# The last group's weight preparation and partition crossing, split per pair of samples, with its semaphores and engine schedule

A Trainium2 kernel in raw Bass, reviewed for correctness before it was run.

## The reference

~~~python
import numpy as np
import jax
import jax.numpy as jnp
def _softmax(x, axis=-1):
    return jax.nn.softmax(x, axis=axis)
def _gelu(x):
    return jax.nn.gelu(x, approximate=True)
def _silu(x):
    return jax.nn.silu(x)
def _sigmoid(x):
    return jax.nn.sigmoid(x)
def _layernorm(x, axis=-1, eps=1e-05):
    m = jnp.mean(x, axis=axis, keepdims=True)
    v = jnp.var(x, axis=axis, keepdims=True)
    return (x - m) / jnp.sqrt(v + eps)
def _scatter_add(tgt, idx, src, axis=0):
    return tgt.at[idx].add(src)
def _segment_sum(src, seg, n):
    return jax.ops.segment_sum(src, seg, n)
kernel_name = 'mk_cond_resid_d1_seqx_r4_586c96'
def setup_inputs(seed: int=0):
    np.random.seed(seed)
    _w = jnp.asarray
    def _rec_inputs():
        import jax
        import jax.numpy as jnp
        _rk = jax.random.key(seed)
        x = -0.0003929 + 0.9999 * jax.random.normal(jax.random.fold_in(_rk, 1), (128, 64, 1024), jnp.float32)
        _lenS = 64 - jax.random.randint(jax.random.fold_in(_rk, 7), (128,), 0, max(1, 64 // 4) + 1, jnp.int32)
        _lenS2 = 64 - jax.random.randint(jax.random.fold_in(_rk, 8), (128,), 0, max(1, 64 // 4) + 1, jnp.int32)
        cond_512 = 0.00782532 + 1.00527 * jax.random.normal(jax.random.fold_in(_rk, 11), (128, 128), jnp.float32)
        return (x, cond_512)
    x, cond_512 = _rec_inputs()
    def _L0_cond_setup():
        import jax, jax.numpy as jnp
        from jax import lax
        import numpy as np
        CIN, COUT, K, STYLE_DIM = (64, 64, 3, 128)
        N_LAYERS = 4
        TYPES = ('same', 'upsample', 'same', 'downsample')
        SCALE = 1.0 / float(np.sqrt(CIN * K ** 2))
        EPS = 1e-08
        _BK = np.array([1.0, 3.0, 3.0, 1.0], dtype=np.float32)
        BLUR_K = _BK / _BK.sum()
        def _blur(x, kern, pad):
            B, C, _ = x.shape
            xp = jnp.pad(x, ((0, 0), (0, 0), (pad[0], pad[1])))
            w = jnp.broadcast_to(kern.astype(x.dtype)[None, None, :], (C, 1, kern.shape[0]))
            return lax.conv_general_dilated(xp, w, (1,), 'VALID', feature_group_count=C, dimension_numbers=('NCH', 'OIH', 'NCH'))
        def _conv_same(x, w):
            p = (K - 1) // 2
            return lax.conv_general_dilated(x[None], w, (1,), [(p, p)], dimension_numbers=('NCH', 'OIH', 'NCH'))[0]
        def _conv_down(x, w):
            return lax.conv_general_dilated(x[None], w, (2,), 'VALID', dimension_numbers=('NCH', 'OIH', 'NCH'))[0]
        def _conv_up(x, w_t):
            return lax.conv_transpose(x[None], w_t, (2,), 'VALID', dimension_numbers=('NCH', 'IOH', 'NCH'), transpose_kernel=True)[0]
        def _layer(x, style, w, b, mw, mb, typ):
            s = style @ mw.T + mb
            weight = SCALE * w * s[:, None, :, None]
            demod = lax.rsqrt(jnp.sum(weight * weight, axis=(2, 3)) + EPS)
            weight = weight * demod[:, :, None, None]
            blur_k = jnp.asarray(BLUR_K)
            if typ == 'same':
                out = jax.vmap(_conv_same)(x, weight) + b[None, :, None]
            elif typ == 'upsample':
                out = jax.vmap(_conv_up)(x, weight.transpose(0, 2, 1, 3)) + b[None, :, None]
                out = _blur(out, 2.0 * blur_k, (1, 1))
            elif typ == 'downsample':
                xb = _blur(x, blur_k, (2, 2))
                out = jax.vmap(_conv_down)(xb, weight) + b[None, :, None]
            else:
                raise NotImplementedError(typ)
            return out
        key = jax.random.key(seed)
        ks = jax.random.split(key, 6)
        B, L = (16, 1024)
        return {'x': jax.random.normal(ks[0], (B, CIN, L), dtype=jnp.float32), 'style': jax.random.normal(ks[1], (B, STYLE_DIM), dtype=jnp.float32), 'weights': jax.random.normal(ks[2], (N_LAYERS, COUT, CIN, K), dtype=jnp.float32), 'biases': jax.random.normal(ks[3], (N_LAYERS, COUT), dtype=jnp.float32) * 0.1, 'mod_w': jax.random.normal(ks[4], (N_LAYERS, CIN, STYLE_DIM), dtype=jnp.float32) / np.sqrt(STYLE_DIM), 'mod_b': 1.0 + 0.1 * jax.random.normal(ks[5], (N_LAYERS, CIN), dtype=jnp.float32)}
    _L0_cond_all = _L0_cond_setup()
    _L0_cond_in = {k: v for k, v in _L0_cond_all.items() if k in ('weights', 'biases', 'mod_w', 'mod_b')}
    del _L0_cond_all
    return {'x': x, 'cond_512': cond_512, 'L0_cond_weights': _L0_cond_in['weights'], 'L0_cond_biases': _L0_cond_in['biases'], 'L0_cond_mod_w': _L0_cond_in['mod_w'], 'L0_cond_mod_b': _L0_cond_in['mod_b']}
def reference(x, cond_512, L0_cond_weights, L0_cond_biases, L0_cond_mod_w, L0_cond_mod_b):
    import jax
    import jax.numpy as jnp
    def _L0_cond_ref(x, style, weights, biases, mod_w, mod_b):
        import jax, jax.numpy as jnp
        from jax import lax
        import numpy as np
        CIN, COUT, K, STYLE_DIM = (64, 64, 3, 128)
        N_LAYERS = 4
        TYPES = ('same', 'upsample', 'same', 'downsample')
        SCALE = 1.0 / float(np.sqrt(CIN * K ** 2))
        EPS = 1e-08
        _BK = np.array([1.0, 3.0, 3.0, 1.0], dtype=np.float32)
        BLUR_K = _BK / _BK.sum()
        def _blur(x, kern, pad):
            B, C, _ = x.shape
            xp = jnp.pad(x, ((0, 0), (0, 0), (pad[0], pad[1])))
            w = jnp.broadcast_to(kern.astype(x.dtype)[None, None, :], (C, 1, kern.shape[0]))
            return lax.conv_general_dilated(xp, w, (1,), 'VALID', feature_group_count=C, dimension_numbers=('NCH', 'OIH', 'NCH'))
        def _conv_same(x, w):
            p = (K - 1) // 2
            return lax.conv_general_dilated(x[None], w, (1,), [(p, p)], dimension_numbers=('NCH', 'OIH', 'NCH'))[0]
        def _conv_down(x, w):
            return lax.conv_general_dilated(x[None], w, (2,), 'VALID', dimension_numbers=('NCH', 'OIH', 'NCH'))[0]
        def _conv_up(x, w_t):
            return lax.conv_transpose(x[None], w_t, (2,), 'VALID', dimension_numbers=('NCH', 'IOH', 'NCH'), transpose_kernel=True)[0]
        def _layer(x, style, w, b, mw, mb, typ):
            s = style @ mw.T + mb
            weight = SCALE * w * s[:, None, :, None]
            demod = lax.rsqrt(jnp.sum(weight * weight, axis=(2, 3)) + EPS)
            weight = weight * demod[:, :, None, None]
            blur_k = jnp.asarray(BLUR_K)
            if typ == 'same':
                out = jax.vmap(_conv_same)(x, weight) + b[None, :, None]
            elif typ == 'upsample':
                out = jax.vmap(_conv_up)(x, weight.transpose(0, 2, 1, 3)) + b[None, :, None]
                out = _blur(out, 2.0 * blur_k, (1, 1))
            elif typ == 'downsample':
                xb = _blur(x, blur_k, (2, 2))
                out = jax.vmap(_conv_down)(xb, weight) + b[None, :, None]
            else:
                raise NotImplementedError(typ)
            return out
        out = x
        for i, typ in enumerate(TYPES):
            out = _layer(out, style, weights[i], biases[i], mod_w[i], mod_b[i], typ)
        return out
    x = x + _L0_cond_ref(x, cond_512, L0_cond_weights, L0_cond_biases, L0_cond_mod_w, L0_cond_mod_b)
    return x
_drawn_inputs = setup_inputs
def setup_inputs(seed=0):
    import zlib
    import numpy as np
    out = dict(_drawn_inputs(seed))
    spreads = {}
    factors = {}
    for name, (base, spread) in spreads.items():
        noise = np.random.default_rng([zlib.crc32(name.encode()), seed]).standard_normal(out[name].shape)
        drawn = base * np.exp(spread * noise) if base else spread * noise
        out[name] = jnp.asarray(drawn.astype(out[name].dtype))
    for name, factor in factors.items():
        out[name] = (out[name] * factor).astype(out[name].dtype)
    return out
~~~

## The kernel before

This version passed the check below.

Parts that the change does not touch are left out, as marked.

~~~python
from contextlib import ExitStack
import concourse.bass as bass
from concourse import mybir
ALU = mybir.AluOpType
ACT = mybir.ActivationFunctionType
F32 = mybir.dt.float32
F32R = mybir.dt.float32r
B = 128
C = 64
NG = 4
NGR = B // NG
NC = NG * C
Q = 2
NQ = B // Q
H = 256
XW = H + 2
EC = 32
XR = 3
XH = 3
TR = 2
YR = 2
NP = 4
NX = 9
JUNK = 20
EPS = 1e-8 * (C * 9)
PROLOGUE = [(0, 0), (0, 1), (0, 2), (0, 3), (0, 4), (0, 5), (0, 6), (1, 0), (1, 1)]
FIRST = [[(1, 2), (1, 3)], [(1, 4), (1, 5), (1, 6)], [(2, 0), (2, 1)], [(2, 2), (2, 3), (3, 0), (3, 1)]]
SLOTS = [[(1, 4), (1, 5), (1, 6)], [(2, 2)], [(2, 3)], [(3, 0), (3, 1)]]
S0, W0, W1, S2, W2, W3, W4 = range(7)
PARTS = [slice(S0, W1 + 1), slice(S2, W3 + 1)]
# ... lines 31 to 34 left out
ORDER = PROLOGUE + [x for b in range(B) for x in units_of(b)]
PLACE = {x: n for n, x in enumerate(ORDER)}
def build(nc, xin, xe, cw, a2, b1, q3, ed, wt2, wt, m2, m301, eye, out, oute):
    with ExitStack() as ctx:
        def sb(name, shape, dt=F32):
            return ctx.enter_context(nc.sbuf_tensor(name, shape, dt))
        def sem(name):
            return ctx.enter_context(nc.semaphore(name))
        X = sb("X", [128, XR, Q, 4, XW])
        xh = sb("xh", [128, XH, Q, 3, XW], F32R)
        xl = sb("xl", [128, XH, Q, 3, XW], F32R)
        T = sb("T", [128, TR, Q, 2, H])
        Wf = sb("Wf", [128, 2, 7, 128])
        W = sb("W", [128, 2, 7, 2, 2, 2, 128], F32R)
        M = sb("M", [128, 2, 2, 128], F32R)
# ... lines 50 to 56 left out
        ID = sb("ID", [128, 2, 128])
# ... lines 58 to 66 left out
        E = sb("E", [128, 4, 3, 128])
        MS = sb("MS", [128, 2 * 128 + 8])
        EYE = sb("EYE", [128, 128])
        S = sb("S", [128, 4, B])
        DD = sb("DD", [128, 4, B])
        RR = sb("RR", [128, 4, B])
# ... lines 73 to 82 left out
        XE = sb("XE", [128, B, 8])
        EP = sb("EP", [128, B, 3])
        ZE = sb("ZE", [128, EC, 7])
        Y = sb("Y", [128, EC, 12])
        U = sb("U", [128, EC, 10])
        HH = sb("HH", [128, EC, 10])
# ... lines 89 to 93 left out
        WT = Tw[0:64, 0:768].rearrange("p (l t m) -> p l t m", l=4, t=3)
        A2f = Tw[:, 768:1280]
        Cf = Tw[:, 1280:1792].rearrange("p (d m) -> p d m", d=4)
        SQ = X[0:64, XR - 1].rearrange("p q e k -> p (q e k)")[:, 0:1536].rearrange("p (l t m) -> p l t m", l=4, t=3)
        M301 = flat3(Wf, 0, 384)
        eyes = [EYE[:]] + [flat3(Wf, a, a + 128) for a in (384, 512, 640)]
        ST = MS[:, 128:256]
        BB = MS[:, 256:264].rearrange("p (k l) -> p k l", k=2)
        b1w = flat(b1s, 0, 4 * C).rearrange("p (s c) -> p s c", s=4)
        B1hw, B1lw = (t[:].rearrange("p a v b -> p (a v b)") for t in (B1h, B1l))
        XS = flat(b1s, 0, 8 * EC).rearrange("p (b n) -> p b n", n=8)
        XB = flat(b1s, 8 * EC, 15 * EC).rearrange("p (b n) -> p b n", n=7)
        Y2 = flat(RR, 0, 10 * EC).rearrange("p (b n) -> p b n", n=10)
        def psum(name):
            return ctx.enter_context(nc.psum_tensor(name, [128, 512], F32))
        pg = [psum(f"pg{i}") for i in range(NP)]
        pe_ = psum("pe")
        py = [psum(f"py{i}") for i in range(YR)]
        ps = psum("ps")
        pm = ps[:, 0:H]
        RP = pe_[:, 128:512].rearrange("p (l b) -> p l b", l=3)
        kp = pe_[0:64, 128:256]
        scales = {2: pg[3][:, 0:128], 3: pg[2][:, 0:128], 0: ps[:, 0:128], 1: ps[:, 128:256]}
        s_in = {n: sem("i_" + n) for n in ("m2", "m301", "wt2", "wt", "q3", "a2", "cw", "b1", "ed", "xe", "eye")}
        s_x = [sem(f"x{i}") for i in range(XR)]
        s_st = [sem(f"st{i}") for i in range(TR)]
        s_w = [sem("w0"), sem("w1")]
        s_w0, s_w1 = sem("w00"), sem("w01")
        s_h0, s_l0, s_sa = sem("h0"), sem("l0"), sem("sa")
        s_xh, s_xl = sem("xh"), sem("xl")
        s_s, s_cd = sem("s"), sem("cd")
        s_a, s_ae, s_p, s_y, s_eo = (sem(n) for n in ("a", "ae", "p", "y", "eo"))
        s_c, s_ce = sem("c"), sem("ce")
        s_q3f, s_q3h, s_q3l = sem("q3f"), sem("q3h"), sem("q3l")
        s_q2h, s_q2l, s_gh, s_gl, s_wh, s_wl = (sem(n) for n in ("q2h", "q2l", "gh", "gl", "wh", "wl"))
        s_id = sem("id")
        s_e, s_ed = sem("e"), sem("ed")
        s_a2, s_cl, s_b1d = sem("a2l"), sem("cl"), sem("b1d")
        s_pp, s_ch, s_eps, s_ms, s_sq, s_ss, s_rr, s_sc, s_k0, s_b1, s_j, s_ey, s_vh, s_vl, s_k = (
            sem(n) for n in ("pp", "ch", "eps", "ms", "sq", "ss", "rr", "sc", "k0", "b1", "j", "ey", "vh", "vl", "k"))
        PP_S2, PP_E2, PP_S3, PP_S01, PP_B1, PP_E01, PP_E3, PP_K1, PP_K2, PP_K3 = range(1, 11)
        SC_S3, SC_D32, SC_D21, SC_D, SC_K2, SC_K3, SC_CV = range(1, 8)
        K_A2, K_B1, K_C, K_K1 = 1, 2, 3, 4
        AT = {2: 0, 0: 1, 1: 2, 3: 3}
        L = {0: 0, 1: 1, 3: 2, 2: 3}
        r32 = lambda ap: ap.bitcast(F32)
        def bc(ap, n):
            return ap.unsqueeze(2).to_broadcast([ap.shape[0], ap.shape[1], n])
        def bc2(ap, n):
            return ap.rearrange("p (a b) -> p a b", a=2).unsqueeze(2).to_broadcast([ap.shape[0], 2, n * C, 2])
        def split_mm(eng, o, wh_, wl_, rh, rl, first, last, onto=False):
            eng.matmul(o, wh_, rh, start=first, stop=False, skip_group_check=onto)
            eng.matmul(o, wh_, rl, start=False, stop=False, skip_group_check=onto)
            return eng.matmul(o, wl_, rh, start=False, stop=last, skip_group_check=onto)
        def lone_mm(eng, o, wh_, wl_, r, first, last):
            eng.matmul(o, wh_, r, start=first, stop=False)
            return eng.matmul(o, wl_, r, start=False, stop=last)
        def lone_low(eng, h, f):
            return eng.tensor_tensor(h, f, r32(h), ALU.subtract)
        gs = lambda ap, g: ap[:, g * NG:(g + 1) * NG]
        bank = lambda ap, v: ap[:, 0:256 * v].rearrange("p (a v m) -> p a v m", a=2, v=v)
        cols = lambda ap: ap.rearrange("p a (m b) -> p a m b", b=2) if len(ap.shape) == 3 else ap.rearrange(
            "p a v (m b) -> p a (v m) b", b=2)
        cnt = lambda g, u: PLACE[g, u] + 1
        q3b = lambda: q3s[:].rearrange("p v o -> p (v o)").unsqueeze(2).to_broadcast([128, 2 * C, 2])
        q3d = lambda g, a: D32[:, g * NG + 2 * a:g * NG + 2 * a + 2].unsqueeze(1).to_broadcast([128, 2 * C, 2])
        taps_of = lambda g, t, k: W[:, g % 2, PARTS[k], t, :, 0].rearrange("p v a m -> p a v m")
        lo, hi = slice(0, 64), slice(64, 128)
        two = lambda ap: ap.rearrange("p (l b) -> p l b", l=2)
        crossed = lambda g: 16 * (NX * (g // 2 + 1) - (3 if g == NGR - 1 else 0))
        block = ctx.enter_context(nc.Block())
        @block.sync
        def _(sp):
            for n, dst, src in (("m2", MS[:], m2),
                                ("m301", M301, m301),
                                ("q3", q3s[:], q3.rearrange("p (k o) -> p k o", k=2)),
                                ("b1", b1w, b1.rearrange("p (s c) -> p s c", s=4)),
                                ("a2", A2f, a2)):
                sp.dma_start(dst, src).then_inc(s_in[n], 16)
            def load(n):
                if n == XR - 1:
                    sp.wait_ge(s_pp, PP_E3)
# ... lines 176 to 179 left out
            def store(n):
                sp.wait_ge(s_y, Q * (n + 1))
                sp.dma_start(out[n * Q:(n + 1) * Q].rearrange("b p e k -> p b e k"), T[:, n % TR]
                             ).then_inc(s_st[n % TR], 16)
            def cross(g, k):
                w = r32(W[:, g % 2])
                sp.wait_ge(s_wh, 3 * g + k + 1)
                sp.wait_ge(s_wl, 3 * g + k + 1)
                a = slice(0 if g else 1, 2)
                if k == 0:
                    sp.dma_start(w[hi, S0:W1 + 1, :, a, 1], w[lo, S0:W1 + 1, :, a, 0]).then_inc(s_w[g % 2], 16)
                    sp.dma_start(w[lo, S0, :, a, 1], w[hi, W0, :, a, 0]).then_inc(s_w[g % 2], 16)
                    sp.dma_start(w[lo, W1, :, a, 1], w[hi, W0, :, a, 0]).then_inc(s_w[g % 2], 16)
                elif k == 1:
                    sp.dma_start(w[hi, S2:W3 + 1, :, a, 1], w[lo, S2:W3 + 1, :, a, 0]).then_inc(s_w[g % 2], 16)
                    sp.dma_start(w[lo, W2, :, a, 1], w[hi, W1, :, a, 0]).then_inc(s_w[g % 2], 16)
                    sp.dma_start(w[lo, W3:W4 + 1, :, a, 1], w[hi, W2:W3 + 1, :, a, 0]).then_inc(s_w[g % 2], 16)
                else:
                    sp.dma_start(w[lo, W4, :, a, 0], r32(M[lo, :, a])).then_inc(s_w[g % 2], 16)
                    sp.dma_start(w[hi, W4, :, a, 1], r32(M[lo, :, a])).then_inc(s_w[g % 2], 16)
                    sp.dma_start(w[lo, S2, :, a, 1], r32(M[hi, :, a])).then_inc(s_w[g % 2], 16)
            load(0)
            for n, dst, src in (("cw", Cf, cw.rearrange("p (d m) -> p d m", d=4)),
                                ("ed", E[:], ed.rearrange("p (l t m) -> p l t m", l=4, t=3))):
                sp.dma_start(dst, src).then_inc(s_in[n], 16)
            sp.wait_ge(s_k0, K_B1)
            for p in (lo, hi):
                sp.dma_start(r32(B1dh[p, :]), r32(B1hw[lo, 2 * C:11 * C])).then_inc(s_b1d, 16)
            sp.wait_ge(s_b1, 1)
            for p in (lo, hi):
                sp.dma_start(r32(B1dl[p, :]), r32(B1lw[lo, 2 * C:11 * C])).then_inc(s_b1d, 16)
            load(1)
            load(2)
            sp.dma_start(XE[:], xe).then_inc(s_in["xe"], 16)
            w = r32(W[:, 0])
            sp.wait_ge(s_h0, 1)
            sp.wait_ge(s_l0, 1)
            sp.dma_start(w[hi, S0:W1 + 1, :, 0, 1], w[lo, S0:W1 + 1, :, 0, 0]).then_inc(s_w0, 16)
            sp.dma_start(w[lo, S0, :, 0, 1], w[hi, W0, :, 0, 0]).then_inc(s_w0, 16)
            sp.dma_start(w[lo, W1, :, 0, 1], w[hi, W0, :, 0, 0]).then_inc(s_w1, 16)
            for k in range(3):
                cross(0, k)
            for g in range(NGR):
                n = NG // Q * g
                if n + XR < NQ:
                    load(n + XR)
                last = g + 2 == NGR
                if last:
                    cross(g + 1, 0)
                if n:
                    store(n - 1)
                if last:
                    cross(g + 1, 1)
                elif g + 1 < NGR:
                    for k in range(3):
                        cross(g + 1, k)
                if n + 1 + XR < NQ:
                    load(n + 1 + XR)
                store(n)
            sp.wait_ge(s_ed, 5 * (B // EC))
            sp.dma_start(oute, EP[:]).then_inc(s_eo, 16)
            n = NQ - 1
            for q in range(Q):
                sp.wait_ge(s_y, Q * n + q + 1)
                sp.dma_start(out[n * Q + q], T[:, n % TR, q]).then_inc(s_st[n % TR], 16)
            for i in range(TR):
                sp.wait_ge(s_st[i], 16 * (len(range(i, NQ, TR)) + (Q - 1 if i == n % TR else 0)))
            sp.wait_ge(s_eo, 16)
        @block.tensor
        def _(pe):
            def taps(b, o, e, js, onto=False):
                g, i = divmod(b, NG)
                n, q = divmod(b, Q)
                for k, (j, start, stop) in enumerate(js):
                    w = [W[:, g % 2, j, t, i // 2].rearrange("p r (o b) -> p (r o) b", b=2)[:, :, i % 2]
                         for t in range(2)]
                    m = split_mm(pe, o, w[0], w[1], xh[:, n % XH, q, e, k:k + H], xl[:, n % XH, q, e, k:k + H], start, stop, onto)
                return m
            def conv_shared(b):
                g, i = divmod(b, NG)
                n, q = divmod(b, Q)
                if b == 0:
                    pe.wait_ge(s_h0, 2)
                    pe.wait_ge(s_l0, 2)
                    pe.wait_ge(s_w0, 16 * 2)
                    pe.wait_ge(s_vh, 2)
                    pe.wait_ge(s_vl, 2)
                elif i == 0 or b == Q:
                    pe.wait_ge(s_wh, 3 * g + 2)
                    pe.wait_ge(s_wl, 3 * g + 2)
                    pe.wait_ge(s_w[g % 2], crossed(g))
                if b == B - NG:
                    pe.wait_ge(s_vh, 3)
                    pe.wait_ge(s_vl, 3)
                if q == 0:
                    pe.wait_ge(s_xh, n + 1)
                    pe.wait_ge(s_xl, n + 1)
                if b:
                    pe.wait_ge(s_ae, b)
                taps(b, pm, XO, ((S0, True, False), (S2, False, False), (W4, False, True))).then_inc(s_a, 1)
            def conv_rest(b):
                pe.wait_ge(s_ae, b + 1)
                if b == 0:
                    pe.wait_ge(s_w1, 16)
                o = py[b % YR]
                taps(b, o[:, H:2 * H], XO1, ((W1, False, False), (W3, False, True)), True)
                taps(b, o[:, 0:H], XE0, ((W0, False, False), (W2, False, False), (W4, False, True)), True).then_inc(s_p, 1)
            def unit(g, u):
                n = PLACE[g, u]
                o = [bank(pg[n % NP], 1)[:, :, 0]] if u in (1, 6) else [bank(pg[n % NP], 2)[:, :, v] for v in range(2)]
                if n >= NP:
                    h, v = ORDER[n - NP]
                    if v < 2:
                        pe.wait_ge(s_q2l, 2 * h + v + 1)
                    elif v < 4:
                        pe.wait_ge(s_gl, 3 * h + 2 * v - 3)
                    else:
                        pe.wait_ge(s_ce, n - NP + 1)
                def a_(p, d):
                    return [t[:, 256 * p + 128 * d:256 * p + 128 * d + 128] for t in (A2h, A2l)]
                def b_(o, v, p, first, last):
                    if p < 2:
                        w = [t[:, 2 * v - p + 1].rearrange("p r i -> p (r i)") for t in (B1h, B1l)]
                        return split_mm(pe, o, *w, Q2h[:, :, p], Q2l[:, :, p], first, last)
                    w = [t[:, (0, 4 * C, 7 * C)[v - 1]:(2 * C, 6 * C, 9 * C)[v - 1]] for t in (B1dh, B1dl)]
                    return lone_mm(pe, o, *w, Q2h[:, :, 2], first, last)
                def c_(o, v, p, first, last):
                    d = v - p
                    if p < 3:
# ... lines 309 to 454 left out
        def _(act):
            act.dma_start(WT[:, 0], wt2.rearrange("p (t m) -> p t m", t=3)).then_inc(s_in["wt2"], 16)
            act.dma_start(WT[:, 1:4], wt.rearrange("p (l t m) -> p l t m", l=3, t=3)).then_inc(s_in["wt"], 16)
            act.dma_start(EYE[:], eye).then_inc(s_in["eye"], 16)
            def x_high(n):
                act.wait_ge(s_x[n % XR], 16 * (n // XR + 1))
                act.wait_ge(s_s, n + 1)
                if n >= XH:
                    act.wait_ge(s_p, Q * (n - XH + 1))
                act.copy(xh[:, n % XH], X[:, n % XR, :, 1:4]).then_inc(s_xh, 1)
            def shared_copy(b):
                act.wait_ge(s_a, b + 1)
                if b >= YR:
# ... lines 468 to 470 left out
            def result(b):
                n, q = divmod(b, Q)
                act.wait_ge(s_p, b + 1)
                if q == 0 and n >= TR:
                    act.wait_ge(s_st[n % TR], 16 * (n // TR))
# ... lines 476 to 484 left out
            def q3_high(g):
                act.wait_ge(s_q3f, g + 1)
                if g:
                    act.wait_ge(s_c, cnt(g - 1, 1))
                act.copy(Q3h[:], Q3f[:]).then_inc(s_q3h, 1)
            def high(g, u):
                act.wait_ge(s_ce, cnt(g, u))
                k = 1 if u == 1 else 2
                src = bank(pg[PLACE[g, u] % NP], k)
                if u < 2:
                    if g:
                        act.wait_ge(s_c, cnt(g - 1, 3))
                    act.copy(Q2h[:, :, 2 * u:2 * u + k], src).then_inc(s_q2h, 1)
                else:
                    if g:
                        act.wait_ge(s_c, cnt(g - 1, 6))
                    act.copy(Gh[:, :, 2 * u - 4:2 * u - 2], src).then_inc(s_gh, 1)
            def w_high(g, k):
                if k < 2:
                    act.wait_ge(s_cd, 2 * g + k + 1)
                    if g >= 2:
                        act.wait_ge(s_p, NG * (g - 1))
                    act.copy(taps_of(g, 0, k), Wf[:, :, PARTS[k]]).then_inc(s_wh, 1)
                else:
                    act.wait_ge(s_ce, cnt(g, 6))
                    if g:
                        act.wait_ge(s_w[(g - 1) % 2], crossed(g - 1))
                    act.copy(M[:, 0], Wf[:, :, W4]).then_inc(s_wh, 1)
            def pair_high(a, k):
                s_ = (s_wh if a else s_h0)
                if k < 2:
                    act.wait_ge(s_cd, k + 1)
                    act.copy(W[:, 0, PARTS[k], 0, a, 0], Wf[:, a, PARTS[k]]).then_inc(s_, 1)
                else:
                    act.wait_ge(s_ce, cnt(0, 6))
                    act.copy(M[:, 0, a], Wf[:, a, W4]).then_inc(s_, 1)
            def square(a, e):
                return act.activation(SQ[:, a:e].rearrange("p l t (d m) -> p (l t) d m", d=2),
                                      WT[:, a:e].rearrange("p l t m -> p (l t) m").unsqueeze(2).to_broadcast(
                                          [64, 3 * (e - a), 2, C]), ACT.Square).then_inc(s_sq, 1)
            def root(r, e):
                return act.activation(r, e, ACT.Abs_reciprocal_sqrt, bias=eps[:, 0:1]).then_inc(s_rr, 1)
            act.wait_ge(s_eps, 1)
            act.activation(RR[:, 0, 0:1], eps[:], ACT.Abs_reciprocal_sqrt)
            act.wait_ge(s_in["wt2"], 16)
            square(0, 1)
            act.wait_ge(s_in["m2"], 16)
            act.wait_ge(s_pp, PP_S2)
            act.activation(tmp[0:64, L[2]], scales[2][0:64], ACT.Square, bias=BB[0:64, 1, 2:3]).then_inc(s_ss, 1)
# ... lines 534 to 537 left out
            act.wait_ge(s_in["a2"], 16)
            act.copy(A2h[:], A2f).then_inc(s_k0, 1)
            act.wait_ge(s_in["q3"], 16)
            act.wait_ge(s_sc, SC_D32)
            for i in range(NG):
                m = act.mul(Q3h[:, i // 2].rearrange("p v (o b) -> p v o b", b=2)[:, :, :, i % 2], q3s[:], D32[:, i:i + 1])
            m.then_inc(s_q3h, 1)
            act.wait_ge(s_pp, PP_S01)
            for l in (2, 1):
                act.activation(S[:, l], scales[l], ACT.Identity, bias=BB[:, 1, l:l + 1]).then_inc(s_sa, 1)
            act.wait_ge(s_pp, PP_B1)
            act.wait_ge(s_ms, 1)
# ... lines 550 to 555 left out
            act.wait_ge(s_in["cw"], 16)
            act.copy(Ch[:], Cf).then_inc(s_k0, 1)
            high(0, 0)
            high(0, 1)
            act.wait_ge(s_pp, PP_E01)
            root(RR[:, 0:2], two(py[1][:, 0:256]))
            act.activation(S[:, 0], scales[0], ACT.Identity, bias=BB[:, 1, 0:1]).then_inc(s_sa, 1)
            act.wait_ge(s_pp, PP_E3)
            root(RR[:, 2], py[0][:, 0:128])
# ... lines 565 to 575 left out
            m = act.copy(W[lo, 0, W3:W4 + 1, 0, 0, 1], Wf[hi, 0, W2:W3 + 1])
            m.then_inc(s_vh, 1)
            for p, d, r, q in ((lo, W4, 0, lo), (hi, W4, 1, lo), (lo, S2, 1, hi)):
                m = act.copy(W[p, 0, d, 0, 0, r], Wf[q, 0, W4])
            m.then_inc(s_vh, 1)
            for k in range(3):
                pair_high(1, k)
# ... lines 583 to 591 left out
            result(0)
            w_high(1, 0)
            result(1)
            shared_copy(2)
            w_high(1, 1)
            w_high(1, 2)
            high(2, 0)
            high(2, 1)
            q3_full(3)
            q3_high(3)
            shared_copy(3)
            x_high(2)
            high(2, 2)
            high(2, 3)
            high(3, 0)
            high(3, 1)
            q3_full(4)
            for b in range(NG, B):
                g, i = divmod(b, NG)
                result(b - 2)
                n = b // Q + 1
                if b % Q == 0 and n < NQ:
                    x_high(n)
                last = g + 2 == NGR
                if last:
                    shared_copy(b)
                for x in units_of(b):
                    if x[1] == 4:
                        w_high(x[0], 0)
                    elif x[1] < 4:
                        high(*x)
                if not last:
                    shared_copy(b)
                for x in units_of(b):
                    if x[1] == 4:
                        w_high(x[0], 1)
                        w_high(x[0], 2)
                        if last:
                            for p, d, r, q in ((lo, W4, 0, lo), (hi, W4, 1, lo), (lo, S2, 1, hi)):
                                m = act.copy(W[p, (g + 1) % 2, d, 0, :, r], Wf[q, :, W4])
                            m.then_inc(s_vh, 1)
                if i == 1 and g + 3 < NGR:
                    q3_high(g + 3)
                if i == 3 and g + 4 < NGR:
                    q3_full(g + 4)
            result(B - 2)
            result(B - 1)
        @block.gpsimd
        def _(pool):
            pool.memset(eps[:], EPS).then_inc(s_eps, 1)
            for t in (B1hw, B1lw):
                pool.memset(r32(t[:, 0:C]), 0.0)
                m = pool.memset(r32(t[:, 11 * C:12 * C]), 0.0)
            m.then_inc(s_ms, 1)
            for d in range(2):
                pool.memset(r32(W[lo, d, W0, :, :, 1]), 0.0)
            for r in range(XR - 1):
                pool.memset(X[:, r, :, 3, XW - 1:XW], 0.0)
# ... lines 650 to 664 left out
            def q3_low(g):
                pool.wait_ge(s_q3h, g + 1)
                pool.tensor_tensor(Q3l[:], Q3f[:, :, 0], r32(Q3h[:, :, 0]), ALU.subtract).then_inc(s_q3l, 1)
                pool.wait_ge(s_q3l, 2 * g + 1)
                lone_low(pool, Q3h[hi, :, 1], Q3f[hi, :, 1]).then_inc(s_q3l, 1)
                pool.wait_ge(s_q3l, 2 * g + 2)
            def identity(g):
# ... lines 672 to 675 left out
            def columns(n):
# ... lines 677 to 680 left out
                pool.tensor_tensor(x[:, :, 3, 0:XW - 1], x[:, :, 0, 1:XW], x[:, :, 1, 0:XW - 1], ALU.subtract)
                pool.tensor_tensor(x[:, :, 2], x[:, :, 0], x[:, :, 1], ALU.subtract).then_inc(s_s, 1)
            def x_low(n):
                pool.wait_ge(s_xh, n + 1)
                pool.tensor_tensor(xl[:, n % XH], X[:, n % XR, :, 1:4], r32(xh[:, n % XH]), ALU.subtract).then_inc(s_xl, 1)
            pool.wait_ge(s_sc, SC_D21)
            columns(0)
            pool.wait_ge(s_k0, K_C)
            pool.tensor_tensor(Cl[:], Cf, r32(Ch[:]), ALU.subtract).then_inc(s_cl, 1)
            q3_full(1)
            pool.wait_ge(s_k, 1)
# ... lines 692 to 694 left out
            q3_low(1)
            pool.wait_ge(s_vl, 2)
            pool.wait_ge(s_c, cnt(1, 1))
            columns(1)
            q3_full(2)
            identity(1)
            x_low(1)
            q3_low(2)
            for b in range(B):
                g, i = divmod(b, NG)
                n = b // Q + 2
                if b % Q == 0 and XR - 1 <= n < NQ:
                    columns(n)
                if i == 1 and g + 3 < NGR:
                    q3_low(g + 3)
                if i == 3 and g + 2 < NGR:
                    identity(g + 2)
        @block.vector
        def _(dve):
            chain = [0]
            def link(ins):
                chain[0] += 1
                ins.then_inc(s_ch, 1)
                dve.wait_ge(s_ch, chain[0])
            def reached(ins):
                ins.then_inc(s_sc, 1)
            tt = dve.tensor_tensor
            bias = lambda l: BB[:, 0, l:l + 1]
            def x_low(n):
                dve.wait_ge(s_xh, n + 1)
                tt(xl[:, n % XH], X[:, n % XR, :, 1:4], r32(xh[:, n % XH]), ALU.subtract).then_inc(s_xl, 1)
            def full(g, u):
                n = PLACE[g, u]
                dve.wait_ge(s_c, n + 1)
                k = 1 if u in (1, 6) else 2
                src = cols(bank(pg[n % NP], k))
                if u < 2:
# ... lines 732 to 734 left out
                elif u < 6:
                    if g:
                        dve.wait_ge(s_wh, 3 * g)
                        dve.wait_ge(s_wl, 3 * g)
                    v = slice(W0, W1 + 1) if u == 4 else slice(W2, W3 + 1)
                    m = tt(cols(Wf[:, :, v]), src, bc2(gs(S[:, 0], g), k), ALU.mult)
# ... lines 741 to 746 left out
                else:
                    dve.wait_ge(s_cd, 2 * g + 2)
                    m = tt(cols(Wf[lo, :, W4:W4 + 1]), cols(bank(pg[n % NP], 1)[lo]), bc2(gs(S[lo, 0], g), k), ALU.mult)
                m.then_inc(s_ce, 1)
            def low(g, u):
                k = 1 if u == 1 else 2
                src = bank(pg[PLACE[g, u] % NP], k)
                if u == 0:
                    dve.wait_ge(s_q2h, 2 * g + 1)
                    tt(Q2l[:], src, r32(Q2h[:, :, 0:2]), ALU.subtract).then_inc(s_q2l, 1)
                elif u == 1:
                    dve.wait_ge(s_q2h, 2 * g + 2)
                    lone_low(dve, Q2h[hi, :, 2], src[hi, :, 0]).then_inc(s_q2l, 1)
                elif u == 2:
                    dve.wait_ge(s_gh, 2 * g + 1)
                    tt(Gl[:, :, 0:2], src, r32(Gh[:, :, 0:2]), ALU.subtract).then_inc(s_gl, 1)
                else:
                    dve.wait_ge(s_gh, 2 * g + 2)
                    tt(Gl[:, :, 2], src[:, :, 0], r32(Gh[:, :, 2]), ALU.subtract).then_inc(s_gl, 1)
                    lone_low(dve, Gh[hi, :, 3], src[hi, :, 1]).then_inc(s_gl, 1)
            def w_sum(g, k):
                if k == 0:
                    dve.wait_ge(s_ce, cnt(g, 4))
                    tt(Wf[:, :, S0], Wf[:, :, W0], Wf[:, :, W1], ALU.add).then_inc(s_cd, 1)
                else:
                    dve.wait_ge(s_ce, cnt(g, 5))
                    tt(Wf[:, :, S2], Wf[:, :, W2], Wf[:, :, W3], ALU.add)
                    tt(Wf[hi, :, W4], Wf[hi, :, W1], Wf[hi, :, W2], ALU.add).then_inc(s_cd, 1)
            def w_low(g, k):
                dve.wait_ge(s_wh, 3 * g + k + 1)
                if k < 2:
                    m = tt(taps_of(g, 1, k), Wf[:, :, PARTS[k]], r32(taps_of(g, 0, k)), ALU.subtract)
                else:
                    m = tt(M[:, 1], Wf[:, :, W4], r32(M[:, 0]), ALU.subtract)
                m.then_inc(s_wl, 1)
            def edge_in(c):
                cs = slice(c * EC, (c + 1) * EC)
                tt(XS, XE[:, cs, :], bc(S[:, 0, cs], 8), ALU.mult).then_inc(s_ed, 1)
            def edge(c, k, half):
# ... lines 786 to 810 left out
                elif k == 2:
# ... lines 812 to 814 left out
                    dve.scalar_tensor_tensor(out=XB, in0=Y1[:, :, 0:7], scalar=0.125, in1=bc(S[:, 3, cs], 7),
                                             op0=ALU.mult, op1=ALU.mult).then_inc(s_ed, 1)
                else:
                    dve.scalar_tensor_tensor(out=EP[:, cs], in0=Y1[:, :, 0:3], scalar=BB[:, 0, 3:4], in1=XE[:, cs, 1:4],
                                             op0=ALU.add, op1=ALU.add).then_inc(s_ed, 1)
# ... lines 820 to 822 left out
                if k == 0:
                    return dve.scalar_tensor_tensor(out=t, in0=e, scalar=EPS, in1=RR[:, l], op0=ALU.add, op1=ALU.mult)
                if k == 1:
                    return dve.scalar_tensor_tensor(out=t, in0=t, scalar=-0.5, in1=RR[:, l], op0=ALU.mult, op1=ALU.mult)
                return dve.scalar_tensor_tensor(out=DD[:, l], in0=t, scalar=1.5, in1=RR[:, l], op0=ALU.add, op1=ALU.mult)
            def pair_low(a, k):
                dve.wait_ge(s_wh if a else s_h0, k + 1)
                if k < 2:
                    m = tt(W[:, 0, PARTS[k], 1, a, 0], Wf[:, a, PARTS[k]], r32(W[:, 0, PARTS[k], 0, a, 0]), ALU.subtract)
                else:
                    m = tt(M[:, 1, a], Wf[:, a, W4], r32(M[:, 0, a]), ALU.subtract)
                m.then_inc(s_wl if a else s_l0, 1)
            def pair_lows(k):
                if k == 1:
                    for p, d, q, e in ((hi, slice(S2, W3 + 1), lo, slice(S2, W3 + 1)), (lo, slice(W2, W2 + 1), hi, slice(W1, W1 + 1)),
                                       (lo, slice(W3, W4 + 1), hi, slice(W2, W3 + 1))):
                        m = tt(W[p, 0, d, 1, 0, 1], Wf[q, 0, e], r32(W[q, 0, e, 0, 0, 0]), ALU.subtract)
                else:
                    dve.wait_ge(s_h0, 3)
                    for p, d, r, q in ((lo, W4, 0, lo), (hi, W4, 1, lo), (lo, S2, 1, hi)):
                        m = tt(W[p, 0, d, 1, 0, r], Wf[q, 0, W4], r32(M[q, 0, 0]), ALU.subtract)
                m.then_inc(s_vl, 1)
            def units_full(g):
                full(g, 4)
                w_sum(g, 0)
                full(g, 5)
                w_low(g, 0)
                dve.wait_ge(s_id, g + 1)
                tt(Wf[lo, :, W2], Wf[lo, :, W2], ID[lo], ALU.add).then_inc(s_ce, 1)
                w_sum(g, 1)
                full(g, 6)
            dve.memset(r32(A2h[:]), 0.0).then_inc(s_j, 1)
            for d in range(2):
                dve.memset(r32(W[hi, d, W4, :, :, 0]), 0.0)
            stt = dve.scalar_tensor_tensor
            dve.wait_ge(s_in["m2"], 16)
# ... lines 859 to 870 left out
            dve.wait_ge(s_k0, K_A2)
            tt(A2l[:], A2f, r32(A2h[:]), ALU.subtract).then_inc(s_a2, 1)
            dve.wait_ge(s_q3f, 1)
            dve.wait_ge(s_q3h, 1)
            tt(Q3l[:], Q3f[:, :, 0], r32(Q3h[:, :, 0]), ALU.subtract).then_inc(s_q3l, 1)
            lone_low(dve, Q3h[hi, :, 1], Q3f[hi, :, 1]).then_inc(s_q3l, 1)
            dve.wait_ge(s_sa, 2)
            reached(tt(D21[:], S[:, 1], S[:, 2], ALU.mult))
            dve.wait_ge(s_k0, K_B1)
            dve.wait_ge(s_ms, 1)
            tt(B1lw[:, C:11 * C].rearrange("p (m h c) -> p m h c", m=5, h=2),
               py[0][:, 0:5 * C].rearrange("p (m c) -> p m c", m=5).unsqueeze(2).to_broadcast([128, 5, 2, C]),
               r32(B1hw[:, C:11 * C]).rearrange("p (m h c) -> p m h c", m=5, h=2), ALU.subtract).then_inc(s_b1, 1)
            dve.wait_ge(s_sc, SC_D21)
            full(0, 0)
# ... lines 886 to 902 left out
            reached(stt(out=inv3[:], in0=py[0][:, 0:128], scalar=EPS, in1=DD[:, L[3]], op0=ALU.add, op1=ALU.mult))
            dve.wait_ge(s_sa, 3)
            full(0, 4)
            w_sum(0, 0)
            full(0, 5)
            pair_low(0, 0)
            dve.wait_ge(s_id, 1)
            tt(Wf[lo, :, W2], Wf[lo, :, W2], ID[lo], ALU.add).then_inc(s_ce, 1)
            w_sum(0, 1)
            full(0, 6)
# ... lines 913 to 954 left out
            full(3, 1)
            low(3, 0)
            low(3, 1)
            dve.wait_ge(s_xl, 2)
            x_low(2)
            for b in range(NG, B):
                g, i = divmod(b, NG)
                us = units_of(b)
                n = (b + 1) // Q
                first = g + 2 >= NGR
                if first and b % Q == 1 and n < NQ and b != B - 2 * NG + 1:
                    x_low(n)
                if i == 1 and g + 1 < NGR:
                    w_low(g + 1, 1)
                for x in us:
                    full(*x)
                    if x[1] in (4, 5):
                        w_sum(x[0], x[1] - 4)
                if not first and b % Q == 1 and n < NQ:
                    x_low(n)
                for x in us:
                    if x[1] < 4:
                        low(*x)
                if b == B - 2 * NG:
                    x_low(n + 1)
                if i == 0 and g + 1 < NGR:
                    w_low(g + 1, 0)
                elif i == 1 and g + 1 < NGR:
                    w_low(g + 1, 2)
                    if g + 2 == NGR:
                        for p, d, r, q in ((lo, W4, 0, lo), (hi, W4, 1, lo), (lo, S2, 1, hi)):
                            m = tt(W[p, (g + 1) % 2, d, 1, :, r], Wf[q, :, W4], r32(M[q, 0]), ALU.subtract)
                        m.then_inc(s_vl, 1)
                if i == 2:
                    if g % 2 == 1:
                        edge(*divmod(g // 2, 4), 0)
                    if g % 2 == 0 or g == NGR - 1:
                        edge(*divmod((g - 1) // 2, 4), 1)
def layouts(x, cond_512, w, bia, mw, mb):
    import numpy as np
    f = np.float32
    B, C, L = x.shape
    xp = np.zeros((B, C, L + 8), f); xp[:, :, 4:L + 4] = x
    xin = xp.reshape(B, C, XW, 2, 2).transpose(0, 4, 1, 3, 2).reshape(B, 128, 2, XW)
    xe = np.concatenate([xp[:, :, 3:11], xp[:, :, L - 3:L + 5][:, :, ::-1]], axis=1).transpose(1, 0, 2)
# ... lines 1000 to 1034 left out
_ORDER = ["xin", "xe", "cw", "a2", "b1", "q3", "ed", "wt2", "wt", "m2", "m301", "eye"]
def kernel(x, cond_512, L0_cond_weights, L0_cond_biases, L0_cond_mod_w, L0_cond_mod_b):
# ... lines 1037 to 1043 left out
    args = [nc.dram_tensor(f"in_{n}", d[n].shape, F32, kind="ExternalInput").ap() for n in _ORDER]
    out = nc.dram_tensor("out_0", (B, 128, 2, H), F32, kind="ExternalOutput").ap()
    oute = nc.dram_tensor("out_1", (128, B, 3), F32, kind="ExternalOutput").ap()
# ... lines 1047 to 1054 left out
~~~

## The change

The last group of four samples gets its modulated weights in two halves, one per pair of samples, so that the convolution of the first pair can start before the second pair's weights are ready. ACT writes the rounded parts with `last_high`, DVE the remainders with `last_low`, and SP copies each pair across partitions with `last_cross`; the new counters `s_hl` and `s_ll` pace them. PE waits per pair through `last_crossed(a)`. The final x splits are moved, and Pool's `columns` calls get new waits, to fit around this work.

~~~diff
--- before.py
+++ after.py
@@ -118,9 +118,9 @@
         s_x = [sem(f"x{i}") for i in range(XR)]
         s_st = [sem(f"st{i}") for i in range(TR)]
         s_w = [sem("w0"), sem("w1")]
         s_w0, s_w1 = sem("w00"), sem("w01")
-        s_h0, s_l0, s_sa = sem("h0"), sem("l0"), sem("sa")
+        s_h0, s_l0, s_sa, s_hl, s_ll = (sem(n) for n in ("h0", "l0", "sa", "hl", "ll"))
         s_xh, s_xl = sem("xh"), sem("xl")
         s_s, s_cd = sem("s"), sem("cd")
         s_a, s_ae, s_p, s_y, s_eo = (sem(n) for n in ("a", "ae", "p", "y", "eo"))
         s_c, s_ce = sem("c"), sem("ce")
@@ -159,9 +159,10 @@
         q3d = lambda g, a: D32[:, g * NG + 2 * a:g * NG + 2 * a + 2].unsqueeze(1).to_broadcast([128, 2 * C, 2])
         taps_of = lambda g, t, k: W[:, g % 2, PARTS[k], t, :, 0].rearrange("p v a m -> p a v m")
         lo, hi = slice(0, 64), slice(64, 128)
         two = lambda ap: ap.rearrange("p (l b) -> p l b", l=2)
-        crossed = lambda g: 16 * (NX * (g // 2 + 1) - (3 if g == NGR - 1 else 0))
+        crossed = lambda g: 16 * NX * (g // 2 + 1)
+        last_crossed = lambda a: crossed(NGR - 3) + 16 * 6 * (a + 1)
         block = ctx.enter_context(nc.Block())
         @block.sync
         def _(sp):
             for n, dst, src in (("m2", MS[:], m2),
@@ -197,8 +198,21 @@
                 else:
                     sp.dma_start(w[lo, W4, :, a, 0], r32(M[lo, :, a])).then_inc(s_w[g % 2], 16)
                     sp.dma_start(w[hi, W4, :, a, 1], r32(M[lo, :, a])).then_inc(s_w[g % 2], 16)
                     sp.dma_start(w[lo, S2, :, a, 1], r32(M[hi, :, a])).then_inc(s_w[g % 2], 16)
+            def last_cross(a):
+                w = r32(W[:, (NGR - 1) % 2])
+                sw = s_w[(NGR - 1) % 2]
+                sp.wait_ge(s_hl, 2 * a + 1)
+                sp.wait_ge(s_ll, 2 * a + 1)
+                sp.dma_start(w[hi, S0:W1 + 1, :, a, 1], w[lo, S0:W1 + 1, :, a, 0]).then_inc(sw, 16)
+                sp.dma_start(w[lo, S0, :, a, 1], w[hi, W0, :, a, 0]).then_inc(sw, 16)
+                sp.dma_start(w[lo, W1, :, a, 1], w[hi, W0, :, a, 0]).then_inc(sw, 16)
+                sp.wait_ge(s_hl, 2 * a + 2)
+                sp.wait_ge(s_ll, 2 * a + 2)
+                sp.dma_start(w[hi, S2:W3 + 1, :, a, 1], w[lo, S2:W3 + 1, :, a, 0]).then_inc(sw, 16)
+                sp.dma_start(w[lo, W2, :, a, 1], w[hi, W1, :, a, 0]).then_inc(sw, 16)
+                sp.dma_start(w[lo, W3:W4 + 1, :, a, 1], w[hi, W2:W3 + 1, :, a, 0]).then_inc(sw, 16)
             load(0)
             for n, dst, src in (("cw", Cf, cw.rearrange("p (d m) -> p d m", d=4)),
                                 ("ed", E[:], ed.rearrange("p (l t m) -> p l t m", l=4, t=3))):
                 sp.dma_start(dst, src).then_inc(s_in[n], 16)
@@ -224,13 +238,13 @@
                 if n + XR < NQ:
                     load(n + XR)
                 last = g + 2 == NGR
                 if last:
-                    cross(g + 1, 0)
+                    last_cross(0)
                 if n:
                     store(n - 1)
                 if last:
-                    cross(g + 1, 1)
+                    last_cross(1)
                 elif g + 1 < NGR:
                     for k in range(3):
                         cross(g + 1, k)
                 if n + 1 + XR < NQ:
@@ -263,15 +277,18 @@
                     pe.wait_ge(s_l0, 2)
                     pe.wait_ge(s_w0, 16 * 2)
                     pe.wait_ge(s_vh, 2)
                     pe.wait_ge(s_vl, 2)
+                elif g == NGR - 1 and q == 0:
+                    pe.wait_ge(s_hl, 2 * (i // Q) + 2)
+                    pe.wait_ge(s_ll, 2 * (i // Q) + 2)
+                    pe.wait_ge(s_w[g % 2], last_crossed(i // Q))
+                    pe.wait_ge(s_vh, 3)
+                    pe.wait_ge(s_vl, 3)
                 elif i == 0 or b == Q:
                     pe.wait_ge(s_wh, 3 * g + 2)
                     pe.wait_ge(s_wl, 3 * g + 2)
                     pe.wait_ge(s_w[g % 2], crossed(g))
-                if b == B - NG:
-                    pe.wait_ge(s_vh, 3)
-                    pe.wait_ge(s_vl, 3)
                 if q == 0:
                     pe.wait_ge(s_xh, n + 1)
                     pe.wait_ge(s_xl, n + 1)
                 if b:
@@ -517,8 +534,12 @@
                     act.copy(W[:, 0, PARTS[k], 0, a, 0], Wf[:, a, PARTS[k]]).then_inc(s_, 1)
                 else:
                     act.wait_ge(s_ce, cnt(0, 6))
                     act.copy(M[:, 0, a], Wf[:, a, W4]).then_inc(s_, 1)
+            def last_high(a, k):
+                act.wait_ge(s_cd, 2 * (NGR - 1) + k + 1)
+                act.wait_ge(s_p, NG * (NGR - 2))
+                act.copy(W[:, (NGR - 1) % 2, PARTS[k], 0, a, 0], Wf[:, a, PARTS[k]]).then_inc(s_hl, 1)
             def square(a, e):
                 return act.activation(SQ[:, a:e].rearrange("p l t (d m) -> p (l t) d m", d=2),
                                       WT[:, a:e].rearrange("p l t m -> p (l t) m").unsqueeze(2).to_broadcast(
                                           [64, 3 * (e - a), 2, C]), ACT.Square).then_inc(s_sq, 1)
@@ -609,28 +630,38 @@
             for b in range(NG, B):
                 g, i = divmod(b, NG)
                 result(b - 2)
                 n = b // Q + 1
-                if b % Q == 0 and n < NQ:
+                last = B - 2 * NG
+                if b % Q == 0 and b <= last:
                     x_high(n)
-                last = g + 2 == NGR
-                if last:
+                if b == last:
                     shared_copy(b)
+                    w_high(NGR - 1, 2)
+                    last_high(0, 0)
+                    continue
+                if b == last + 1:
+                    last_high(0, 1)
                 for x in units_of(b):
                     if x[1] == 4:
                         w_high(x[0], 0)
                     elif x[1] < 4:
                         high(*x)
-                if not last:
-                    shared_copy(b)
+                shared_copy(b)
                 for x in units_of(b):
                     if x[1] == 4:
                         w_high(x[0], 1)
                         w_high(x[0], 2)
-                        if last:
-                            for p, d, r, q in ((lo, W4, 0, lo), (hi, W4, 1, lo), (lo, S2, 1, hi)):
-                                m = act.copy(W[p, (g + 1) % 2, d, 0, :, r], Wf[q, :, W4])
-                            m.then_inc(s_vh, 1)
+                if b == last + 1:
+                    last_high(1, 0)
+                    last_high(1, 1)
+                    for p, d, r, q in ((lo, W4, 0, lo), (hi, W4, 1, lo), (lo, S2, 1, hi)):
+                        m = act.copy(W[p, (NGR - 1) % 2, d, 0, :, r], Wf[q, :, W4])
+                    m.then_inc(s_vh, 1)
+                elif b == last + 2:
+                    x_high(n)
+                elif b == last + 3:
+                    x_high(n + 1)
                 if i == 1 and g + 3 < NGR:
                     q3_high(g + 3)
                 if i == 3 and g + 4 < NGR:
                     q3_full(g + 4)
@@ -703,8 +734,12 @@
             for b in range(B):
                 g, i = divmod(b, NG)
                 n = b // Q + 2
                 if b % Q == 0 and XR - 1 <= n < NQ:
+                    if i == 2 and g == NGR - 3:
+                        pool.wait_ge(s_wl, 3 * (g + 1) + 2)
+                    elif i == 2 and g == NGR - 2:
+                        pool.wait_ge(s_ll, 4)
                     columns(n)
                 if i == 1 and g + 3 < NGR:
                     q3_low(g + 3)
                 if i == 3 and g + 2 < NGR:
@@ -831,8 +866,12 @@
                     m = tt(W[:, 0, PARTS[k], 1, a, 0], Wf[:, a, PARTS[k]], r32(W[:, 0, PARTS[k], 0, a, 0]), ALU.subtract)
                 else:
                     m = tt(M[:, 1, a], Wf[:, a, W4], r32(M[:, 0, a]), ALU.subtract)
                 m.then_inc(s_wl if a else s_l0, 1)
+            def last_low(a, k):
+                dve.wait_ge(s_hl, 2 * a + k + 1)
+                w = W[:, (NGR - 1) % 2, PARTS[k], :, a, 0]
+                tt(w[:, :, 1], Wf[:, a, PARTS[k]], r32(w[:, :, 0]), ALU.subtract).then_inc(s_ll, 1)
             def pair_lows(k):
                 if k == 1:
                     for p, d, q, e in ((hi, slice(S2, W3 + 1), lo, slice(S2, W3 + 1)), (lo, slice(W2, W2 + 1), hi, slice(W1, W1 + 1)),
                                        (lo, slice(W3, W4 + 1), hi, slice(W2, W3 + 1))):
@@ -963,9 +1002,9 @@
                 n = (b + 1) // Q
                 first = g + 2 >= NGR
                 if first and b % Q == 1 and n < NQ and b != B - 2 * NG + 1:
                     x_low(n)
-                if i == 1 and g + 1 < NGR:
+                if i == 1 and g + 2 < NGR:
                     w_low(g + 1, 1)
                 for x in us:
                     full(*x)
                     if x[1] in (4, 5):
@@ -976,16 +1015,21 @@
                     if x[1] < 4:
                         low(*x)
                 if b == B - 2 * NG:
                     x_low(n + 1)
-                if i == 0 and g + 1 < NGR:
+                    last_low(0, 0)
+                elif b == B - 2 * NG + 1:
+                    last_low(0, 1)
+                    last_low(1, 0)
+                    last_low(1, 1)
+                    dve.wait_ge(s_wh, 3 * (NGR - 1) + 1)
+                    for p, d, r, q in ((lo, W4, 0, lo), (hi, W4, 1, lo), (lo, S2, 1, hi)):
+                        m = tt(W[p, (NGR - 1) % 2, d, 1, :, r], Wf[q, :, W4], r32(M[q, 0]), ALU.subtract)
+                    m.then_inc(s_vl, 1)
+                elif i == 0 and g + 1 < NGR:
                     w_low(g + 1, 0)
                 elif i == 1 and g + 1 < NGR:
                     w_low(g + 1, 2)
-                    if g + 2 == NGR:
-                        for p, d, r, q in ((lo, W4, 0, lo), (hi, W4, 1, lo), (lo, S2, 1, hi)):
-                            m = tt(W[p, (g + 1) % 2, d, 1, :, r], Wf[q, :, W4], r32(M[q, 0]), ALU.subtract)
-                        m.then_inc(s_vl, 1)
                 if i == 2:
                     if g % 2 == 1:
                         edge(*divmod(g // 2, 4), 0)
                     if g % 2 == 0 or g == NGR - 1:
~~~

## The check

The check is the build for the chip, then a run in the instruction-level simulator with its race detector on. The run must end, and the outputs must be finite and agree with the reference within bounds. The ways it can end:

A. it passes
B. a data race: two accesses to the same memory (SBUF, PSUM or DRAM) that nothing orders, a PSUM bank conflict among them
C. a semaphore race: a wait that different increments can meet, or an increment or clear that is not ordered with a wait and can change what the wait sees
D. deadlock or hang: instructions wait on each other for ever, whether the build finds the cycle, the simulator stops, or the run times out
E. NaN or inf turns up in an output or on the way
F. wrong values: finite, but they differ from the reference by more than the check allows
G. a read of memory that was never written or still holds another tile's data, or an access out of bounds
H. the build refuses the kernel: no space, an operand or instruction that the hardware rules do not allow, or a check of the builder such as low-precision accumulation
I. the chip stops the program with an error

## The review, before the run

The changed tail runs at b = 120 to 127, apart from Pool's new wait at b = 118. Here NGR = 32, and group 31 uses W buffer 1.

**Counts on `s_hl` and `s_ll`.** ACT issues `last_high` (0,0) at b = 120, then (0,1), (1,0) and (1,1) at b = 121, so `s_hl` runs 1 to 4. DVE issues `last_low` in the same order. SP waits 2a+1 and 2a+2, and PE waits 2 and 4. All match.

**`s_wh`, `s_wl`, M.** Group 30 ends at 93 on both. `w_high(31, 2)` makes `s_wh` 94, which is DVE's wait `3 * (NGR - 1) + 1`. Nobody waits for `s_wl` above 93. M is overwritten only after `s_w[0]` reaches `crossed(30)`, so the group 30 copies out of M are done.

**Reuse of W buffer 1.** `last_high` waits `s_p` ≥ 120, so group 29's convolutions are finished. DVE and SP inherit that through `s_hl`. PE reads pair 0 while pair 1 is being written, and the bytes are disjoint.

**Wf.** `last_high` waits `s_cd` 63 and 64. The W4 row is covered by `cnt(31, 6)` inside `w_high(31, 2)`. DVE's reads of its own Wf results in `last_low` and in the W4 remainders are ordered through ACT's semaphores.

**x pipeline.** `x_high(61)`, (62) and (63) land at b = 120, 122 and 123, and `x_low` at DVE b = 120, 123 and 125. The xh slots are freed by `s_p` ≥ 118, 120 and 122. None is missing or doubled.

**Deadlock.** Pool's wait `s_wl` ≥ 92 is met at DVE b = 117, and `s_ll` ≥ 4 at DVE b = 121. Both precede the `x_high` that needs the columns. `store(59)` sits behind `last_cross(0)`, which needs only ACT and DVE at b = 121. `result(122)`, which needs that store, comes at ACT b = 124. No cycle appears.

**Shapes.** The `last_cross` slices repeat `cross` with an integer pair index, as the group 0 copies already do. Values and zero blocks are unchanged.

**`s_w[1]`, the place that deserves the least trust.** Fifteen odd groups of nine DMAs leave it at 16·135 = 2160. `last_cross(0)` adds six DMAs (96) and `last_cross(1)` six more (96), all on `sw = s_w[(NGR - 1) % 2]`. PE at b = 124 waits `last_crossed(0)` = 2256, and at b = 126 waits 2352.

The first wait is meant to say that pair 0's six copies have landed. Between the two sets SP executes only `store(59)`'s wait on `s_y`, its DMA, and the waits `s_hl` ≥ 3 and `s_ll` ≥ 3. None of these depends on pair 0's DMAs completing, and none depends on PE having passed 2256.

In addition, PE first waits `s_vh` ≥ 3 and `s_vl` ≥ 3 (in either order with the `s_w` wait), and those are signalled after `last_high(1, 1)` and `last_low(1, 1)`. By then SP is free to have issued pair 1's copies. So 96 counts may come from, for instance, five pair 0 copies and one pair 1 copy, with `w[lo, W3:W4 + 1, :, 0, 1]` still in flight.

The Trainium skill's "DMA: Bandwidth & Descriptors" page says that completion is not FIFO per issuing engine, and that in-flight transfers sharing a semaphore can fill each other's count. It advises one semaphore per slot in flight.

The old code never took a partial count here: `crossed(g)` was the full total, and the next set on that semaphore followed PE's use. Group 0's early pair was given `s_w0` and `s_w1`, apart from `s_w[0]`, and x loads and stores have one semaphore per slot. The new intermediate threshold breaks that pattern. In simulated time the copies probably finish in order, so values would come out right; the race detector should object to the wait itself. It might instead report PE's read of W against the DMA write. It passes only if same-queue DMAs are taken as completing in order.

Chances: A 0.20, B 0.08, C 0.66, D 0.03, E 0.005, F 0.01, G 0.005, H 0.01, I 0.00.

Forecast: C.

## The result

The version failed with a semaphore race.

~~~text
SemaphoreRace: PE (I-6694) waits for semaphore $117 w1 >= 2256, which can be met by SP (I-782) (incremented it to 2176), SP (I-783) (incremented it to 2192), SP (I-784) (incremented it to 2208), SP (I-787) (incremented it to 2224), SP (I-788) (incremented it to 2240), SP (I-789) (incremented it to 2256) and also by SP (I-787) (incremented it to 2224), SP (I-788) (incremented it to 2240), SP (I-789) (incremented it to 2256), SP (I-794) (incremented it to 2272), SP (I-795) (incremented it to 2288), SP (I-796) (incremented it to 2304): on hardware the wait may pass after either.
~~~

## The repair

A later version passed the same check. Against the failing version:

~~~diff
--- before.py
+++ after.py
@@ -114,18 +114,19 @@
         RP = pe_[:, 128:512].rearrange("p (l b) -> p l b", l=3)
         kp = pe_[0:64, 128:256]
         scales = {2: pg[3][:, 0:128], 3: pg[2][:, 0:128], 0: ps[:, 0:128], 1: ps[:, 128:256]}
         s_in = {n: sem("i_" + n) for n in ("m2", "m301", "wt2", "wt", "q3", "a2", "cw", "b1", "ed", "xe", "eye")}
         s_x = [sem(f"x{i}") for i in range(XR)]
         s_st = [sem(f"st{i}") for i in range(TR)]
         s_w = [sem("w0"), sem("w1")]
         s_w0, s_w1 = sem("w00"), sem("w01")
         s_h0, s_l0, s_sa, s_hl, s_ll = (sem(n) for n in ("h0", "l0", "sa", "hl", "ll"))
+        s_wz = [sem("wz0"), sem("wz1")]
         s_xh, s_xl = sem("xh"), sem("xl")
         s_s, s_cd = sem("s"), sem("cd")
         s_a, s_ae, s_p, s_y, s_eo = (sem(n) for n in ("a", "ae", "p", "y", "eo"))
         s_c, s_ce = sem("c"), sem("ce")
         s_q3f, s_q3h, s_q3l = sem("q3f"), sem("q3h"), sem("q3l")
         s_q2h, s_q2l, s_gh, s_gl, s_wh, s_wl = (sem(n) for n in ("q2h", "q2l", "gh", "gl", "wh", "wl"))
         s_id = sem("id")
         s_e, s_ed = sem("e"), sem("ed")
         s_a2, s_cl, s_b1d = sem("a2l"), sem("cl"), sem("b1d")
@@ -155,19 +156,18 @@
         cols = lambda ap: ap.rearrange("p a (m b) -> p a m b", b=2) if len(ap.shape) == 3 else ap.rearrange(
             "p a v (m b) -> p a (v m) b", b=2)
         cnt = lambda g, u: PLACE[g, u] + 1
         q3b = lambda: q3s[:].rearrange("p v o -> p (v o)").unsqueeze(2).to_broadcast([128, 2 * C, 2])
         q3d = lambda g, a: D32[:, g * NG + 2 * a:g * NG + 2 * a + 2].unsqueeze(1).to_broadcast([128, 2 * C, 2])
         taps_of = lambda g, t, k: W[:, g % 2, PARTS[k], t, :, 0].rearrange("p v a m -> p a v m")
         lo, hi = slice(0, 64), slice(64, 128)
         two = lambda ap: ap.rearrange("p (l b) -> p l b", l=2)
         crossed = lambda g: 16 * NX * (g // 2 + 1)
-        last_crossed = lambda a: crossed(NGR - 3) + 16 * 6 * (a + 1)
         block = ctx.enter_context(nc.Block())
         @block.sync
         def _(sp):
             for n, dst, src in (("m2", MS[:], m2),
                                 ("m301", M301, m301),
                                 ("q3", q3s[:], q3.rearrange("p (k o) -> p k o", k=2)),
                                 ("b1", b1w, b1.rearrange("p (s c) -> p s c", s=4)),
                                 ("a2", A2f, a2)):
                 sp.dma_start(dst, src).then_inc(s_in[n], 16)
@@ -195,19 +195,19 @@
                     sp.dma_start(w[hi, S2:W3 + 1, :, a, 1], w[lo, S2:W3 + 1, :, a, 0]).then_inc(s_w[g % 2], 16)
                     sp.dma_start(w[lo, W2, :, a, 1], w[hi, W1, :, a, 0]).then_inc(s_w[g % 2], 16)
                     sp.dma_start(w[lo, W3:W4 + 1, :, a, 1], w[hi, W2:W3 + 1, :, a, 0]).then_inc(s_w[g % 2], 16)
                 else:
                     sp.dma_start(w[lo, W4, :, a, 0], r32(M[lo, :, a])).then_inc(s_w[g % 2], 16)
                     sp.dma_start(w[hi, W4, :, a, 1], r32(M[lo, :, a])).then_inc(s_w[g % 2], 16)
                     sp.dma_start(w[lo, S2, :, a, 1], r32(M[hi, :, a])).then_inc(s_w[g % 2], 16)
             def last_cross(a):
                 w = r32(W[:, (NGR - 1) % 2])
-                sw = s_w[(NGR - 1) % 2]
+                sw = s_wz[a]
                 sp.wait_ge(s_hl, 2 * a + 1)
                 sp.wait_ge(s_ll, 2 * a + 1)
                 sp.dma_start(w[hi, S0:W1 + 1, :, a, 1], w[lo, S0:W1 + 1, :, a, 0]).then_inc(sw, 16)
                 sp.dma_start(w[lo, S0, :, a, 1], w[hi, W0, :, a, 0]).then_inc(sw, 16)
                 sp.dma_start(w[lo, W1, :, a, 1], w[hi, W0, :, a, 0]).then_inc(sw, 16)
                 sp.wait_ge(s_hl, 2 * a + 2)
                 sp.wait_ge(s_ll, 2 * a + 2)
                 sp.dma_start(w[hi, S2:W3 + 1, :, a, 1], w[lo, S2:W3 + 1, :, a, 0]).then_inc(sw, 16)
                 sp.dma_start(w[lo, W2, :, a, 1], w[hi, W1, :, a, 0]).then_inc(sw, 16)
@@ -275,19 +275,19 @@
                 if b == 0:
                     pe.wait_ge(s_h0, 2)
                     pe.wait_ge(s_l0, 2)
                     pe.wait_ge(s_w0, 16 * 2)
                     pe.wait_ge(s_vh, 2)
                     pe.wait_ge(s_vl, 2)
                 elif g == NGR - 1 and q == 0:
                     pe.wait_ge(s_hl, 2 * (i // Q) + 2)
                     pe.wait_ge(s_ll, 2 * (i // Q) + 2)
-                    pe.wait_ge(s_w[g % 2], last_crossed(i // Q))
+                    pe.wait_ge(s_wz[i // Q], 16 * 6)
                     pe.wait_ge(s_vh, 3)
                     pe.wait_ge(s_vl, 3)
                 elif i == 0 or b == Q:
                     pe.wait_ge(s_wh, 3 * g + 2)
                     pe.wait_ge(s_wl, 3 * g + 2)
                     pe.wait_ge(s_w[g % 2], crossed(g))
                 if q == 0:
                     pe.wait_ge(s_xh, n + 1)
                     pe.wait_ge(s_xl, n + 1)
~~~

## Which parts matter

Each of these was run through the same check:

- only the part of the repair at lines 123 to 123 (from `s_xh, s_xl = sem("xh"), sem("xl")`) of the failing version: failed with a semaphore race, as before
- the repair without its part at lines 164 to 164 (from `last_crossed = lambda a: crossed(NGR - 3) + 16 * 6 * (a + 1)`) of the failing version: passed the check
- the repair without its part at lines 204 to 204 (from `sw = s_w[(NGR - 1) % 2]`) of the failing version: deadlocked ("DeadlockException: Deadlock detected! / simulate(): machine quiescent with 5 timeline(s) still parked — deadlock: /   core 0 I-10922: parked on SemWait { wait: SyncWait { sync_type: semaphore, id: 97, ant_name: Some("barrier_Pool_Activation_PE_DVE_SP_release"), wait_mode: sem_ge_imm, wait_value: Some(1), wait_reg: None }, receive_overhead_ns: 11 }")

## Why

**The fault.** In the failing version both halves of the last group's crossing raise one semaphore. `last_cross` sets `sw = s_w[(NGR - 1) % 2]`, which is `s_w[1]` for a = 0 and for a = 1. PE then waits for a partial total with `pe.wait_ge(s_w[g % 2], last_crossed(i // Q))`.

**The arithmetic.** With NGR = 32 and NX = 9, `crossed(29)` is 16·9·15 = 2160. That is the value of `s_w[1]` once all fifteen earlier odd groups have landed. `last_cross(0)` issues six copies (+96, to 2256) and `last_cross(1)` six more (+96, to 2352). `last_crossed(0)` is 2160 + 96 = 2256, so the first wait asks for six of twelve increments without being able to say which six.

**The order of events.** After `load(63)`, SP's code at g = 30 runs `last_cross(0)`, then `store(59)`, then `last_cross(1)`. The tool's instruction numbers fit that order:
- I-782 to I-784 are pair 0's first three copies.
- Two waits follow, then I-787 to I-789 are pair 0's second three.
- The store's wait and DMA and two more waits follow, then I-794 to I-796 are pair 1's first three.

SP waits there on `s_y`, `s_hl` and `s_ll`. None of them waits for pair 0's copies to land or for PE to have passed 2256. All nine copies can therefore be in flight together. The tool's second set is I-787 to I-789 with I-794 to I-796: 2160 + 6·16 is again 2256, with pair 0's first three copies still missing. Those carry the S0, W0 and W1 taps across partitions for samples 124 and 125.

**Why the earlier code passed.** Its `crossed(31)` was 16·(9·16 − 3) = 2256 as well. There, six copies moved both pairs, and 2256 was the final total of `s_w[1]`. Splitting the crossing turned the same number into a midpoint.

**The repair.** Three edits work together:
- `s_wz = [sem("wz0"), sem("wz1")]` declares one semaphore per pair.
- `sw = s_wz[a]` moves each pair's increments onto its own semaphore.
- `pe.wait_ge(s_wz[i // Q], 16 * 6)` waits for 96.

Only six copies ever raise each semaphore, so 96 can be met by exactly those six. This is a cure: the wait now means what the convolution needs.

**What the runs decide.**
- The declaration alone failed with the race as before.
- The repair without the `sw` change deadlocked. SP's `last_cross(0)` then still raises `s_w[1]`, while PE's wait at sample 124 asks for `s_wz[0]`, which no instruction increments. The printed line shows one timeline parked on a barrier release; that the others hang behind PE is read from the code.
- Keeping the `last_crossed` lambda passed, so deleting it is tidying.
- Changing `sw` without changing PE's wait was not run. By the count, `s_w[1]` would stop at 2160 and PE would wait for ever.

**Not settled.** The output does not show why the tool names this particular second set, whether it treats each batch of three as ordered, or whether the failing version's values were right. The second wait, 2352, is the full total and is not named in the message.

## On a chip

It could do harm on a chip: the Trainium skill's page "DMA: Bandwidth & Descriptors" says that completion is not FIFO per issuing engine and that in-flight DMAs sharing a semaphore can fill each other's count, with stale data measured in one test. Here PE could then read crossed taps of W buffer 1 that still hold group 29's weights, giving finite wrong results for samples 124 and 125. How often that would occur is not shown, and PE's later waits on `s_vh` and `s_vl` may give the copies time to land.

## The review in hindsight

The review named the right place, thresholds and letter. The deciding step was to list what SP waits for between the two sets of copies and to find that "None of these depends on pair 0's DMAs completing, and none depends on PE having passed 2256." Comparing with the old code, where 2256 was the full total, confirmed that the partial threshold was new.

One supporting step does not hold in the code's order. It says "PE first waits `s_vh` ≥ 3 and `s_vl` ≥ 3 (in either order with the `s_w` wait)". In `conv_shared` the `s_w` wait stands before both, with only the `s_hl` and `s_ll` waits ahead of it in that branch. The `s_vh` and `s_vl` waits therefore cannot be used to show that pair 1's copies could be issued before the `s_w` wait passes. The conclusion does not need them: it is enough that nothing holds SP back until pair 0's copies have landed or PE has passed.

Its example of a mixed count, five pair 0 copies and one of pair 1, differs from the tool's three and three. The argument is the same.

## What to carry to other kernels

When a batch of DMAs on one semaphore is split so that a consumer can start early, check whether the old final total has become a midpoint. For such a threshold, check which increments can be in flight at the wait, and whether the later ones are held back until the earlier transfers have landed. If they are not, the parts can be given a semaphore each, as here; move the increments and the wait together: changing the wait without the increments deadlocked here.
